# A change to a kernel

A Trainium2 kernel in Tile for eight cores. Each change is traced through the code before it is run; then its result is given, and at the end why.

## The inputs

From the reference program:

~~~python
kernel_name = 'mk_decoder_postln_d1_seqx_r4_f5e23c'
~~~

The reference program's inputs, by name, type and shape, before any split over the cores:

~~~text
x: bfloat16 [2, 1024, 256]
ctx_1024: bfloat16 [2, 77, 256]
mask_Bx1xSxS2_fk0: bfloat16 [2, 1, 1024, 77]
L0_attn_Wq: bfloat16 [256, 256]
L0_attn_bq: bfloat16 [256]
L0_attn_Wk: bfloat16 [256, 256]
L0_attn_bk: bfloat16 [256]
L0_attn_Wv: bfloat16 [256, 256]
L0_attn_bv: bfloat16 [256]
L0_attn_Wp: bfloat16 [256, 256]
L0_attn_bp: bfloat16 [256]
L0_xattn_Wq: bfloat16 [256, 256]
L0_xattn_bq: bfloat16 [256]
L0_xattn_Wk: bfloat16 [256, 256]
L0_xattn_bk: bfloat16 [256]
L0_xattn_Wv: bfloat16 [256, 256]
L0_xattn_bv: bfloat16 [256]
L0_xattn_Wo: bfloat16 [256, 256]
L0_xattn_bo: bfloat16 [256]
L0_ffn_Wg: bfloat16 [256, 8]
L0_ffn_W1: bfloat16 [8, 256, 512]
L0_ffn_b1: bfloat16 [8, 512]
L0_ffn_W2: bfloat16 [8, 512, 256]
L0_ffn_b2: bfloat16 [8, 256]
~~~

## The kernel

This version passes the check below.

~~~python
import math
import concourse.bass as bass
import concourse.tile as tile
from concourse import mybir
from concourse.masks import make_identity
from concourse.kernels.custom_comms.mesh import tile_mesh_allgather_device
BF = mybir.dt.bfloat16
F32 = mybir.dt.float32
ALU = mybir.AluOpType
ACTF = mybir.ActivationFunctionType
AX = mybir.AxisListType
PSUM = bass.MemoryType.PSUM
EPS = 1e-5
def input_shard_spec():
    return {
        "x": ("core_a", None, None),
        "ctx_1024": ("core_a", None, None),
        "mask_Bx1xSxS2_fk0": ("core_a", None, ("core_b", "hbm"), None),
    }
def kernel(tc, ins, outs):
    nc = tc.nc
    x, ctx, msk = ins["x"], ins["ctx_1024"], ins["mask_Bx1xSxS2_fk0"]
    out = outs[0]
    from contextlib import ExitStack
    with ExitStack() as es:
        cpool = es.enter_context(tc.tile_pool(name="const", bufs=1))
        wpool = es.enter_context(tc.tile_pool(name="work", bufs=2))
        ppool = es.enter_context(tc.tile_pool(name="pexp", bufs=6))
        scps = es.enter_context(tc.tile_pool(name="scps", bufs=2, space=PSUM))
        mmps = es.enter_context(tc.tile_pool(name="mmps", bufs=3, space=PSUM))
        yps_pool = es.enter_context(tc.tile_pool(name="yps", bufs=1, space=PSUM))
        def ctile(shape, dt, name):
            return cpool.tile(shape, dt, name=name, tag=name)
        def mm_bf(shape, name="tp"):
            return mmps.tile(shape, BF, name=name, tag="mm")
        def mm_f(shape, name="mmf"):
            return mmps.tile(shape, F32, name=name, tag="mm")
        vcopy = nc.vector.tensor_copy
        acopy = nc.scalar.copy
        dummy = ctile([128, 512], BF, "dummy")
        nc.vector.memset(dummy[:].bitcast(mybir.dt.uint32), 0)
        for _ in range(2):
            dps = scps.tile([128, 2, 512], F32, name="sc", tag="sc")
            for i in range(4):
                nc.tensor.matmul(dps[:, i % 2, :], lhsT=dummy[:, 0:128], rhs=dummy[:], start=True, stop=True)
        W = {}
        def loadw(eng, key, name):
            W[name] = ctile([128, 2, 256], BF, "W_" + name)
            eng.dma_start(out=W[name][:], in_=ins[key].rearrange("(ob p) c -> p ob c", p=128))
        xT = ctile([128, 2, 8, 128], BF, "xT")
        for cb in range(2):
            nc.sync.dma_start(out=xT[:, cb].rearrange("p a b -> p (a b)"), in_=x[0][:, cb * 128:(cb + 1) * 128], transpose=True)
        loadw(nc.scalar, "L0_attn_Wk", "k")
        loadw(nc.scalar, "L0_attn_Wq", "q")
        pid = nc.gpsimd.partition_id()
        xo = ctile([128, 2, 256], BF, "xo")
        base = (pid % 4) * 256
        nc.gpsimd.dma_start(out=xo[:], in_=x[0, bass.ds(base, 256), :].rearrange("(p j) c -> p j c", j=2))
        ident = ctile([128, 128], BF, "ident")
        make_identity(nc, ident[:])
        loadw(nc.scalar, "L0_attn_Wv", "v")
        brow = ctile([44, 128], BF, "brow")
        def lb(i, k):
            nc.sync.dma_start(out=brow[2 * i:2 * i + 2, :], in_=ins[k].rearrange("(r p) -> r p", p=128))
        lb(0, "L0_attn_bq")
        lb(1, "L0_attn_bk")
        for i, k in enumerate(["L0_attn_bv", "L0_xattn_bq", "L0_xattn_bk", "L0_xattn_bv"]):
            lb(2 + i, k)
        nc.sync.dma_start(out=brow[12:44, :], in_=ins["L0_ffn_b1"].rearrange("e (hb p) -> (e hb) p", p=128))
        loadw(nc.sync, "L0_attn_Wp", "p")
        for n in "qkvo":
            loadw(nc.sync, "L0_xattn_W" + n, "x" + n)
        ctxs = ctile([77, 256], BF, "ctxs")
        nc.sync.dma_start(out=ctxs[:], in_=ctx[0])
        ms = ctile([128, 2, 77], BF, "ms")
        nc.sync.dma_start(out=ms[:], in_=msk[0, 0].rearrange("(p j) k -> p j k", j=2))
        wg = ctile([128, 2, 8], BF, "wg")
        nc.sync.dma_start(out=wg[:], in_=ins["L0_ffn_Wg"].rearrange("(cb p) e -> p cb e", p=128))
        b2 = ctile([8, 256], BF, "b2")
        nc.sync.dma_start(out=b2[:], in_=ins["L0_ffn_b2"][:, :])
        bpr = ctile([128, 2, 256], BF, "bpr")
        nc.sync.dma_start(out=bpr[:, 0, :], in_=ins["L0_attn_bp"][:].partition_broadcast(128))
        nc.sync.dma_start(out=bpr[:, 1, :], in_=ins["L0_xattn_bo"][:].partition_broadcast(128))
        w1 = [ctile([128, 2, 512], BF, f"w1_{e}") for e in range(8)]
        w2 = [ctile([128, 4, 256], BF, f"w2_{e}") for e in range(8)]
        for e in range(8):
            nc.sync.dma_start(out=w1[e][:], in_=ins["L0_ffn_W1"][e].rearrange("(cb p) h -> p cb h", p=128))
            nc.sync.dma_start(out=w2[e][:], in_=ins["L0_ffn_W2"][e].rearrange("(hb p) d -> p hb d", p=128))
        hmask = ctile([128, 8], BF, "hmask")
        nc.gpsimd.memset(hmask[:], 1.0)
        nc.gpsimd.affine_select(out=hmask[:], in_=hmask[:], pattern=[[-16, 8]], compare_op=ALU.is_ge, fill=0.0, base=0, channel_multiplier=1)
        nc.gpsimd.affine_select(out=hmask[:], in_=hmask[:], pattern=[[16, 8]], compare_op=ALU.is_ge, fill=0.0, base=15, channel_multiplier=-1)
        hmaskf = ctile([128, 8, 128], BF, "hmaskf")
        nc.gpsimd.tensor_copy(hmaskf[:], hmask[:].unsqueeze(2).to_broadcast([128, 8, 128]))
        nhalf = ctile([128, 1], F32, "nhalf")
        nc.gpsimd.memset(nhalf[:], -0.5)
        V = [ctile([128, 16, 17], BF, f"V{j}") for j in range(8)]
        for j in range(8):
            nc.gpsimd.memset(V[j][:, :, 16:17], 1.0)
        def transpose_blocks(dst, srcs, eng, kp=128):
            ps = mm_bf([128, len(srcs), kp + kp % 2])
            for i, s in enumerate(srcs):
                nc.tensor.transpose(ps[:, i, :kp], s, ident[:kp, :kp])
            eng(dst, ps[:, :, :kp])
        def flat(ap):
            return ap.rearrange("p b o -> p (b o)")
        asum, wT = {}, {}
        def prep_T(n, src, eng):
            wT[n] = ctile([128, 2, 2, 128], BF, "wT_" + n)
            transpose_blocks(wT[n][:].rearrange("p a b o -> p (a b) o"),
                             [src[:, ob, cb * 128:(cb + 1) * 128] for cb in range(2) for ob in range(2)], eng)
        def scaled(f):
            return lambda o, i: nc.vector.tensor_scalar(o, i, f, None, ALU.mult)
        def sign_of(n):
            sg = ctile([128, 2, 256], BF, "sg_" + n)
            nc.scalar.activation(sg[:], W[n][:], ACTF.Sign)
            return sg
        def abs_rows(n):
            asum[n] = ctile([128, 2], F32, "asum_" + n)
            nc.vector.tensor_reduce(asum[n][:], W[n][:], op=ALU.add, axis=AX.X, apply_absolute_value=True)
        def scale_rows(n, sg):
            sb = ctile([128, 2, 256], BF, "sb_" + n)
            for ob in range(2):
                nc.vector.tensor_scalar(sb[:, ob], sg[:, ob], asum[n][:, ob:ob + 1], 1.0 / 256.0, ALU.mult, ALU.mult)
            return sb
        sgk = sign_of("k")
        sgq = sign_of("q")
        prep_T("k", sgk, scaled(1.0 / 256.0))
        abs_rows("k")
        xoT = ctile([128, 2, 2, 128], BF, "xoT")
        transpose_blocks(xoT[:].rearrange("p a b o -> p (a b) o"),
                         [xo[:, j, cb * 128:(cb + 1) * 128] for cb in range(2) for j in range(2)], vcopy)
        prep_T("q", sgq, scaled(0.25 / 256.0))
        abs_rows("q")
        bT = ctile([128, 44], F32, "bT")
        bTps = mm_bf([128, 4])
        nc.tensor.transpose(bTps[:], brow[0:4, :], ident[:4, :4])
        nc.vector.tensor_scalar(bT[:, 0:2], bTps[:, 0:2], 0.25, None, ALU.mult)
        vcopy(bT[:, 2:4], bTps[:, 2:4])
        KT = [[ctile([128, 512], BF, f"KT{G}{nh}") for nh in range(2)] for G in range(2)]
        def k_proj(G, nh, act):
            ps = mm_f([128, 512])
            for cb in range(2):
                nc.tensor.matmul(ps[:], lhsT=wT["k"][:, cb, G, :], rhs=flat(xT[:, cb, nh * 4:(nh + 1) * 4, :]), start=cb == 0, stop=cb == 1)
            if act:
                nc.scalar.activation(KT[G][nh][:], ps[:], ACTF.Identity, scale=asum["k"][:, G:G + 1], bias=bT[:, 2 + G:3 + G])
            else:
                nc.vector.tensor_scalar(KT[G][nh][:], ps[:], asum["k"][:, G:G + 1], bT[:, 2 + G:3 + G], ALU.mult, ALU.add)
        Qb = [[None, None], [None, None]]
        qts = {}
        def q_proj(G):
            ps = mm_f([128, 2, 128])
            for cb in range(2):
                nc.tensor.matmul(ps[:].rearrange("p a b -> p (a b)"), lhsT=wT["q"][:, cb, G, :], rhs=flat(xoT[:, cb]), start=cb == 0, stop=cb == 1)
            qts[G] = ctile([128, 2, 128], BF, f"qt{G}")
            nc.vector.tensor_scalar(qts[G][:], ps[:], asum["q"][:, G:G + 1], bT[:, G:G + 1], ALU.mult, ALU.add)
        def q_mask(G, j):
            Qb[j][G] = ctile([128, 8, 128], BF, f"qblk{j}{G}")
            nc.vector.tensor_tensor(Qb[j][G][:], qts[G][:, j].unsqueeze(1).to_broadcast([128, 8, 128]), hmaskf[:], ALU.mult)
        k_proj(0, 0, True)
        q_proj(0)
        q_mask(0, 0)
        k_proj(0, 1, True)
        def attention(qblk, kT, v, nkb, yps, shift, lag):
            pend = []
            started = []
            def pv():
                P, G, kb = pend.pop(0)
                for h in range(8):
                    nc.tensor.matmul(yps[:, G * 8 + h, :], lhsT=P[:, h, :], rhs=v(kb, G * 8 + h), start=not started, stop=kb == nkb - 1, skip_group_check=True)
                    started.append(1)
            for G in range(2):
                for kb in range(nkb):
                    ps = scps.tile([128, 8, 128], F32, name="sc", tag="sc")
                    for hf in range(2):
                        nc.tensor.matmul(ps[:, hf * 4:(hf + 1) * 4, :], lhsT=kT(G, kb), rhs=qblk[G][:, hf * 4:(hf + 1) * 4, :], start=True, stop=True)
                    P = ppool.tile([128, 8, 128], BF, name="P", tag="P")
                    nc.scalar.activation(P[:], ps[:], ACTF.Exp, bias=-shift)
                    pend.append((P, G, kb))
                    if len(pend) > lag:
                        pv()
                    yield
            while pend:
                pv()
        def self_attention(j):
            t = yps_pool.tile([128, 16, 17], F32, name="yps", tag="yps")
            yps[j] = t
            yield from attention(Qb[j], lambda G, kb: KT[G][kb // 4][:, (kb % 4) * 128:(kb % 4 + 1) * 128], lambda kb, h: V[kb][:, h, :], 8, t, 40.0, 1)
            yield
        yps = [None, None]
        S = {}
        def v_proj(j):
            ps = mm_f([128, 256])
            for cb in range(2):
                nc.tensor.matmul(ps[:], lhsT=xT[:, cb, j, :], rhs=flat(wT["v"][:, cb]), start=cb == 0, stop=cb == 1)
            vcopy(V[j][:, :, 0:16], ps[:].rearrange("p (h d) -> p h d", d=16))
        def side():
            abs_rows("v")
            prep_T("v", scale_rows("v", sign_of("v")), vcopy)
            for j in range(8):
                v_proj(j)
            yield
            q_proj(1)
            q_mask(1, 0)
            k_proj(1, 0, False)
            yield
            k_proj(1, 1, False)
            yield
            q_mask(0, 1)
            q_mask(1, 1)
            yield
        def side2():
            ps = mm_bf([128, 44])
            nc.tensor.transpose(ps[:], brow[:], ident[:44, :44])
            vcopy(bT[:, 4:44], ps[:, 4:44])
            abs_rows("p")
            prep_T("p", scale_rows("p", sign_of("p")), vcopy)
            yield
            for n in ("xk", "xv"):
                prep_T(n, W[n], vcopy)
            yield
            cT = ctile([128, 2, 77], BF, "cT")
            transpose_blocks(cT[:], [ctxs[:, cb * 128:(cb + 1) * 128] for cb in range(2)], vcopy, kp=77)
            K2 = ctile([128, 2, 77], BF, "K2")
            K2b = ctile([128, 2, 8, 77], BF, "K2b")
            for G in range(2):
                ps = mm_f([128, 77])
                for cb in range(2):
                    nc.tensor.matmul(ps[:], lhsT=wT["xk"][:, cb, G, :], rhs=cT[:, cb, :], start=cb == 0, stop=cb == 1)
                nc.vector.tensor_scalar(K2[:, G], ps[:], bT[:, 8 + G:9 + G], 0.25, ALU.add, ALU.mult)
                nc.vector.tensor_tensor(K2b[:, G], K2[:, G].unsqueeze(1).to_broadcast([128, 8, 77]), hmaskf[:, :, :77], ALU.mult)
            S["K2b"] = K2b
            yield
            V2 = ctile([77, 16, 17], BF, "V2")
            nc.gpsimd.memset(V2[:, :, 16:17], 1.0)
            ps = mm_f([77, 256])
            for cb in range(2):
                nc.tensor.matmul(ps[:], lhsT=cT[:, cb, :], rhs=flat(wT["xv"][:, cb]), start=cb == 0, stop=cb == 1)
            vcopy(V2[:, :, 0:16], ps[:].rearrange("p (h d) -> p h d", d=16))
            S["V2"] = V2
            yield
            for n in ("xq", "xo"):
                prep_T(n, W[n], vcopy)
            yield
            biasP = ctile([128, 2, 256], F32, "biasP")
            for i, (bi, wn) in enumerate([(4, "p"), (10, "xo")]):
                bb = ctile([128, 2, 128], BF, f"bb{i}")
                for cb in range(2):
                    nc.vector.tensor_copy(bb[:, cb, :], bT[:, bi + cb:bi + cb + 1].to_broadcast([128, 128]))
                ps = mm_f([128, 256])
                for cb in range(2):
                    nc.tensor.matmul(ps[:], lhsT=bb[:, cb, :], rhs=flat(wT[wn][:, cb]), start=cb == 0, stop=cb == 1)
                nc.vector.tensor_tensor(biasP[:, i, :], ps[:], bpr[:, i, :], ALU.add)
            xr = ctile([128, 2, 256], F32, "xr")
            for jj in range(2):
                nc.gpsimd.tensor_tensor(xr[:, jj], xo[:, jj], biasP[:, 0], ALU.add)
            S["biasP"], S["xr"] = biasP, xr
            yield
            mmin = ctile([128, 2], F32, "mmin")
            nc.vector.tensor_reduce(mmin[:], ms[:], op=ALU.min, axis=AX.X)
            md = ctile([128, 2, 77], F32, "md")
            emq = ctile([128, 2, 77], BF, "emq")
            for jj in range(2):
                nc.vector.tensor_scalar(md[:, jj], ms[:, jj], mmin[:, jj:jj + 1], None, ALU.subtract)
            nc.scalar.activation(emq[:], md[:], ACTF.Exp, scale=-1e6)
            emT = ctile([77, 2, 128], BF, "emT")
            ps = mm_bf([77, 2, 128])
            for jj in range(2):
                nc.tensor.transpose(ps[:, jj, :], emq[:, jj, :], ident[:])
            vcopy(emT[:], ps[:])
            S["emT"] = emT
            yield
        def wt(shape, dt, name, **kw):
            return wpool.tile(shape, dt, name=name, tag=name, **kw)
        def layernorm(z, outs_):
            st = wt([128, 6], F32, "bst")
            nc.vector.bn_stats(st[:], z)
            mv = wt([128, 2], F32, "bmv")
            nc.vector.bn_aggr(mv[:], st[:])
            ve = wt([128, 1], F32, "bve")
            nc.vector.tensor_scalar(ve[:], mv[:, 1:2], EPS, None, ALU.add)
            rs = wt([128, 1], F32, "brs")
            nc.gpsimd.tensor_tensor(rs[:], ve[:], nhalf[:], ALU.pow)
            for o in outs_:
                nc.vector.tensor_scalar(o, z, mv[:, 0:1], rs[:], ALU.subtract, ALU.mult)
        def norm_heads(yp):
            rd = wt([128, 16, 1], F32, "rd")
            nc.vector.reciprocal(rd[:], yp[:, :, 16:17])
            yn = wt([128, 16, 16], BF, "yn")
            nc.vector.tensor_tensor(yn[:], yp[:, :, 0:16], rd[:].to_broadcast([128, 16, 16]), ALU.mult)
            return yn[:].rearrange("p h d -> p (h d)")
        def toT(src, tag):
            t = wt([128, 2, 128], BF, tag)
            transpose_blocks(t[:], [src[:, cb * 128:(cb + 1) * 128] for cb in range(2)], vcopy)
            return t
        x2s, x2Ts, gates, accs = [None] * 2, [None] * 2, [None] * 2, [None] * 2
        def post(j):
            yn = norm_heads(yps[j])
            yield
            yT = toT(yn, "yT")
            yield
            ps = mm_f([128, 256])
            for cb in range(2):
                nc.tensor.matmul(ps[:], lhsT=yT[:, cb, :], rhs=flat(wT["p"][:, cb]), start=cb == 0, stop=cb == 1)
            z = wt([128, 256], F32, "z")
            nc.vector.tensor_tensor(z[:], ps[:], S["xr"][:, j], ALU.add)
            x1 = wt([128, 256], F32, "x1")
            x1b = wt([128, 256], BF, "x1b")
            layernorm(z[:], [x1b[:], x1[:]])
            yield
            yield
            x1T = toT(x1b, "x1T")
            xr1 = wt([128, 256], F32, "xr1")
            nc.gpsimd.tensor_tensor(xr1[:], x1[:], S["biasP"][:, 1], ALU.add)
            yield
            ps = mm_f([128, 2, 128])
            for G in range(2):
                for cb in range(2):
                    nc.tensor.matmul(ps[:, G, :], lhsT=wT["xq"][:, cb, G, :], rhs=x1T[:, cb, :], start=cb == 0 and G == 0, stop=cb == 1, skip_group_check=True)
            q2 = wt([128, 2, 128], BF, "q2")
            nc.vector.tensor_tensor(q2[:], ps[:], bT[:, 6:8].unsqueeze(2).to_broadcast([128, 2, 128]), ALU.add)
            yield
            y2 = mm_f([128, 16, 17], "y2")
            first = True
            for G in range(2):
                sp = scps.tile([128, 8, 128], F32, name="sc", tag="sc")
                for h in range(8):
                    nc.tensor.matmul(sp[:77, h, :], lhsT=S["K2b"][:, G, h, :], rhs=q2[:, G, :], start=h % 4 == 0, stop=True, skip_group_check=True)
                P = ppool.tile([128, 8, 128], BF, name="P", tag="P")
                nc.scalar.activation(P[:77], sp[:77], ACTF.Exp)
                P2 = ppool.tile([128, 8, 128], BF, name="P2", tag="P2", bufs=2)
                nc.vector.tensor_tensor(P2[:77], P[:77], S["emT"][:, j].unsqueeze(1).to_broadcast([77, 8, 128]), ALU.mult)
                for h in range(8):
                    nc.tensor.matmul(y2[:, G * 8 + h, :], lhsT=P2[:77, h, :], rhs=S["V2"][:, G * 8 + h, :], start=first, stop=True, skip_group_check=True)
                    first = False
                yield
            y2n = norm_heads(y2)
            yield
            y2T = toT(y2n, "yT")
            yield
            ps = mm_f([128, 256])
            for cb in range(2):
                nc.tensor.matmul(ps[:], lhsT=y2T[:, cb, :], rhs=flat(wT["xo"][:, cb]), start=cb == 0, stop=cb == 1)
            z2 = wt([128, 256], F32, "z")
            nc.vector.tensor_tensor(z2[:], ps[:], xr1[:], ALU.add)
            x2 = wt([128, 256], F32, "x2")
            x2b = wt([128, 256], BF, "x2b")
            layernorm(z2[:], [x2b[:], x2[:]])
            yield
            yield
            x2T = toT(x2b, "x2T")
            x2Ts[j] = x2T
            yield
            lps = mm_f([128, 8])
            for cb in range(2):
                nc.tensor.matmul(lps[:], lhsT=x2T[:, cb, :], rhs=wg[:, cb, :], start=cb == 0, stop=cb == 1)
            lg = wt([128, 8], F32, "lg")
            vcopy(lg[:], lps[:])
            mx = wt([128, 8], F32, "mx")
            nc.vector.max(out=mx[:], in_=lg[:])
            nm = wt([128, 1], F32, "nm")
            nc.vector.tensor_scalar(nm[:], mx[:, 0:1], -1.0, None, ALU.mult)
            top2 = wt([128, 8], F32, "top2")
            nc.gpsimd.memset(top2[:, 2:8], 3e38)
            vcopy(top2[:, 0:2], mx[:, 0:2])
            rep = wt([128, 8], F32, "rep")
            nc.vector.match_replace(out=rep[:], in_to_replace=top2[:], in_values=lg[:], imm_value=-3e38)
            sel = wt([128, 8], F32, "sel")
            nc.vector.tensor_tensor(sel[:], rep[:], lg[:], ALU.not_equal)
            yield
            pe = wt([128, 8], F32, "pe")
            nc.scalar.activation(pe[:], lg[:], ACTF.Exp, bias=nm[:])
            sp = wt([128, 8], F32, "sp")
            ssum = wt([128, 1], F32, "ssum")
            nc.vector.tensor_tensor(sp[:], pe[:], sel[:], ALU.mult)
            nc.vector.tensor_reduce(ssum[:], sp[:], op=ALU.add, axis=AX.X)
            nc.vector.reciprocal(ssum[:], ssum[:])
            gate = wt([128, 8], F32, "gate")
            nc.vector.tensor_scalar(gate[:], sp[:], ssum[:], None, ALU.mult)
            gateb = wt([128, 8], BF, "gateb")
            vcopy(gateb[:], gate[:])
            gates[j] = gate
            yield
            gps = mm_bf([8, 128])
            nc.tensor.transpose(gps[:], gateb[:], ident[:])
            gT = wt([8, 128], BF, "gT")
            vcopy(gT[:], gps[:])
            bps = mm_f([128, 256])
            nc.tensor.matmul(bps[:], lhsT=gT[:], rhs=b2[:], start=True, stop=True)
            acc = wt([128, 256], F32, f"acc0_{j}")
            nc.vector.tensor_tensor(acc[:], bps[:], x2[:], ALU.add)
            accs[j] = acc
            yield
        def moe(j):
            for e in range(8):
                hps = scps.tile([128, 2, 512], F32, name="sc", tag="sc")
                for b in range(2):
                    for i in range(2):
                        hb = 2 * b + i
                        for cb in range(2):
                            nc.tensor.matmul(hps[:, b, i * 128:(i + 1) * 128], lhsT=w1[e][:, cb, hb * 128:(hb + 1) * 128], rhs=x2Ts[j][:, cb, :],
                                             start=(i == 0 and cb == 0), stop=cb == 1, skip_group_check=True)
                hT = [wt([128, 2, 128], BF, f"hT{b}", bufs=3) for b in range(2)]
                for i in range(2):
                    ba = bT[:, 12 + e * 4 + i:13 + e * 4 + i]
                    bd = bT[:, 14 + e * 4 + i:15 + e * 4 + i]
                    nc.scalar.activation(hT[0][:, i], hps[:, 0, i * 128:(i + 1) * 128], ACTF.Relu, bias=ba)
                    nc.vector.tensor_scalar(hT[1][:, i], hps[:, 1, i * 128:(i + 1) * 128], bd, 0.0, ALU.add, ALU.max)
                yield
                yp = mm_f([128, 256])
                for hb in range(4):
                    nc.tensor.matmul(yp[:], lhsT=hT[hb // 2][:, hb % 2], rhs=w2[e][:, hb, :], start=hb == 0, stop=hb == 3)
                nacc = wt([128, 256], F32, f"acc{(e + 1) % 2}_{j}")
                nc.vector.scalar_tensor_tensor(nacc[:], yp[:], gates[j][:, e:e + 1], accs[j][:], ALU.mult, ALU.add)
                accs[j] = nacc
                yield
        def finish(j):
            o = ctile([128, 256], BF, f"o{j}")
            layernorm(accs[j][:], [o[:]])
            ev = ctile([128, 8, 256], BF, f"every{j}")
            tile_mesh_allgather_device(tc, ev[:], o[:], "R p f -> S p R f", replica_groups=[list(range(8))])
            dst = out.rearrange("b t c -> (b t c)").rearrange("(r p j f) -> p r j f", r=8, p=128, j=2)
            nc.sync.dma_start(out=dst[:, :, j, :], in_=ev[:])
        def run(g):
            for _ in g:
                pass
        def weave(main, other, k=1):
            for _ in main:
                for _ in range(k):
                    next(other, None)
            run(other)
        from itertools import chain as ichain
        weave(self_attention(0), ichain(side(), side2()))
        weave(self_attention(1), post(0))
        weave(post(1), moe(0))
        finish(0)
        run(moe(1))
        finish(1)
~~~

## The check

Each version is built for the chip and then run in the instruction-level simulator with its race detector on. The run must end, and the outputs must be finite and agree with the reference within bounds. A version can fail by a data race, a semaphore race, a deadlock, NaN or inf, wrong values, a read of memory that it has not written, or a refusal by the build. The simulator fills memory that was never written with NaN and refuses most reads of bytes that still belong to an earlier tile. Tile gives a tile its slot at its first write; tiles of one tag take their slots in the order in which the code first writes them, while other ready work may be reordered; a deadlock over slots is found when the kernel is built. The race detector takes semaphore waits and drains, with what follows from them, as order. Queue order serves between TensorE's matmuls and transposes, except in the row-tile case below; on another engine it does not order a compute instruction's write after an earlier compute instruction's read, whatever the distance. It also counts as data races, when nothing orders them, two engines on one PSUM bank and 32-partition quadrant, reads included; two matmuls from different row tiles of one tiling mode into one bank and quadrant; and two Pool instructions in which different Q7 cores both read or both write the same 16 partitions, the cores being counted from each operand's start partition. A wait on an engine's compute instruction covers its earlier compute instructions. Most reads of SBUF or PSUM bytes last written under another tensor's name are refused, padding included.

## Change 1, to the kernel above

~~~diff
--- before.py
+++ after.py
@@ -11,6 +11,8 @@
 AX = mybir.AxisListType
 PSUM = bass.MemoryType.PSUM
 EPS = 1e-5
+SHIFT = 50.0
+SAFE = 1e30
 def input_shard_spec():
     return {
         "x": ("core_a", None, None),
@@ -94,7 +96,7 @@
         nc.gpsimd.tensor_copy(hmaskf[:], hmask[:].unsqueeze(2).to_broadcast([128, 8, 128]))
         nhalf = ctile([128, 1], F32, "nhalf")
         nc.gpsimd.memset(nhalf[:], -0.5)
-        V = [ctile([128, 16, 17], BF, f"V{j}") for j in range(8)]
+        V = [ctile([128, 16, 17], BF, f"Vs{j}") for j in range(8)]
         for j in range(8):
             nc.gpsimd.memset(V[j][:, :, 16:17], 1.0)
         def transpose_blocks(dst, srcs, eng, kp=128):
@@ -152,7 +154,7 @@
             ps = mm_f([128, 2, 128])
             for cb in range(2):
                 nc.tensor.matmul(ps[:].rearrange("p a b -> p (a b)"), lhsT=wT["q"][:, cb, G, :], rhs=flat(xoT[:, cb]), start=cb == 0, stop=cb == 1)
-            qts[G] = ctile([128, 2, 128], BF, f"qt{G}")
+            qts[G] = ctile([128, 2, 128], BF, f"qtG{G}")
             nc.vector.tensor_scalar(qts[G][:], ps[:], asum["q"][:, G:G + 1], bT[:, G:G + 1], ALU.mult, ALU.add)
         def q_mask(G, j):
             Qb[j][G] = ctile([128, 8, 128], BF, f"qblk{j}{G}")
@@ -185,7 +187,7 @@
         def self_attention(j):
             t = yps_pool.tile([128, 16, 17], F32, name="yps", tag="yps")
             yps[j] = t
-            yield from attention(Qb[j], lambda G, kb: KT[G][kb // 4][:, (kb % 4) * 128:(kb % 4 + 1) * 128], lambda kb, h: V[kb][:, h, :], 8, t, 40.0, 1)
+            yield from attention(Qb[j], lambda G, kb: KT[G][kb // 4][:, (kb % 4) * 128:(kb % 4 + 1) * 128], lambda kb, h: V[kb][:, h, :], 8, t, SHIFT, 1)
             yield
         yps = [None, None]
         S = {}
@@ -283,9 +285,15 @@
             nc.gpsimd.tensor_tensor(rs[:], ve[:], nhalf[:], ALU.pow)
             for o in outs_:
                 nc.vector.tensor_scalar(o, z, mv[:, 0:1], rs[:], ALU.subtract, ALU.mult)
-        def norm_heads(yp):
+        def norm_heads(yp, ok=None):
             rd = wt([128, 16, 1], F32, "rd")
             nc.vector.reciprocal(rd[:], yp[:, :, 16:17])
+            if ok is not None:
+                dn = wt([128, 16, 1], F32, "dn")
+                vcopy(dn[:], yp[:, :, 16:17])
+                ds = wt([128, 16, 1], F32, "ds")
+                nc.gpsimd.tensor_tensor(ds[:], dn[:], rd[:], ALU.add)
+                nc.gpsimd.tensor_scalar(ok, ds[:].rearrange("p h o -> p (h o)"), SAFE, None, ALU.is_le)
             yn = wt([128, 16, 16], BF, "yn")
             nc.vector.tensor_tensor(yn[:], yp[:, :, 0:16], rd[:].to_broadcast([128, 16, 16]), ALU.mult)
             return yn[:].rearrange("p h d -> p (h d)")
@@ -294,8 +302,56 @@
             transpose_blocks(t[:], [src[:, cb * 128:(cb + 1) * 128] for cb in range(2)], vcopy)
             return t
         x2s, x2Ts, gates, accs = [None] * 2, [None] * 2, [None] * 2, [None] * 2
-        def post(j):
-            yn = norm_heads(yps[j])
+        def slow_self(j):
+            yn = wt([128, 16, 16], BF, "yn")
+            for h in range(16):
+                G = h // 8
+                sp = scps.tile([128, 2, 512], F32, name="sc", tag="sc")
+                for nh in range(2):
+                    nc.tensor.matmul(sp[:, nh, :], lhsT=Qb[j][G][:, h % 8, :], rhs=KT[G][nh][:], start=True, stop=True)
+                nm = wt([128, 1], F32, "snm")
+                nc.vector.tensor_reduce(nm[:], sp[:], op=ALU.max, axis=AX.XY)
+                nc.vector.tensor_scalar(nm[:], nm[:], -1.0, None, ALU.mult)
+                P = ppool.tile([128, 8, 128], BF, name="P", tag="P")
+                nc.scalar.activation(P[:], sp[:].rearrange("p a (b k) -> p (a b) k", k=128), ACTF.Exp, bias=nm[:])
+                PT = ppool.tile([128, 8, 128], BF, name="P2", tag="P2", bufs=2)
+                for hf in range(2):
+                    transpose_blocks(PT[:, hf * 4:hf * 4 + 4], [P[:, hf * 4 + k, :] for k in range(4)], vcopy)
+                yp = mm_f([128, 17], "syp")
+                for kb in range(8):
+                    nc.tensor.matmul(yp[:], lhsT=PT[:, kb, :], rhs=V[kb][:, h, :], start=kb == 0, stop=kb == 7)
+                rd = wt([128, 1], F32, "srd")
+                nc.vector.reciprocal(rd[:], yp[:, 16:17])
+                nc.vector.tensor_scalar(yn[:, h, :], yp[:, 0:16], rd[:], None, ALU.mult)
+            return yn[:].rearrange("p h d -> p (h d)")
+        def slow_cross(j, q2):
+            mk = wt([128, 77], F32, "smk")
+            nc.vector.tensor_scalar(mk[:], ms[:, j], -1e6, None, ALU.mult)
+            yn = wt([128, 16, 16], BF, "yn")
+            for h in range(16):
+                sp = mm_f([128, 77])
+                nc.tensor.matmul(sp[:], lhsT=q2[:, h // 8, :], rhs=S["K2b"][:, h // 8, h % 8, :], start=True, stop=True)
+                sc = wt([128, 77], F32, "ssc")
+                nc.vector.tensor_tensor(sc[:], sp[:], mk[:], ALU.add)
+                nm = wt([128, 1], F32, "snm")
+                nc.vector.tensor_reduce(nm[:], sc[:], op=ALU.max, axis=AX.X)
+                nc.vector.tensor_scalar(nm[:], nm[:], -1.0, None, ALU.mult)
+                P = wt([128, 77], BF, "sP")
+                nc.scalar.activation(P[:], sc[:], ACTF.Exp, bias=nm[:])
+                PT = wt([77, 128], BF, "sPT")
+                tp = mm_bf([77, 128])
+                nc.tensor.transpose(tp[:], P[:], ident[:])
+                vcopy(PT[:], tp[:])
+                yp = mm_f([128, 17], "syp")
+                nc.tensor.matmul(yp[:], lhsT=PT[:], rhs=S["V2"][:, h, :], start=True, stop=True)
+                rd = wt([128, 1], F32, "srd")
+                nc.vector.reciprocal(rd[:], yp[:, 16:17])
+                nc.vector.tensor_scalar(yn[:, h, :], yp[:, 0:16], rd[:], None, ALU.mult)
+            return yn[:].rearrange("p h d -> p (h d)")
+        def okcol(j, i):
+            return okt[:, 256 + (2 * j + i) * 16:272 + (2 * j + i) * 16]
+        def post(j, slow=False):
+            yn = slow_self(j) if slow else norm_heads(yps[j], okcol(j, 0))
             yield
             yT = toT(yn, "yT")
             yield
@@ -320,22 +376,25 @@
             q2 = wt([128, 2, 128], BF, "q2")
             nc.vector.tensor_tensor(q2[:], ps[:], bT[:, 6:8].unsqueeze(2).to_broadcast([128, 2, 128]), ALU.add)
             yield
-            y2 = mm_f([128, 16, 17], "y2")
-            first = True
-            for G in range(2):
-                sp = scps.tile([128, 8, 128], F32, name="sc", tag="sc")
-                for h in range(8):
-                    nc.tensor.matmul(sp[:77, h, :], lhsT=S["K2b"][:, G, h, :], rhs=q2[:, G, :], start=h % 4 == 0, stop=True, skip_group_check=True)
-                P = ppool.tile([128, 8, 128], BF, name="P", tag="P")
-                nc.scalar.activation(P[:77], sp[:77], ACTF.Exp)
-                P2 = ppool.tile([128, 8, 128], BF, name="P2", tag="P2", bufs=2)
-                nc.vector.tensor_tensor(P2[:77], P[:77], S["emT"][:, j].unsqueeze(1).to_broadcast([77, 8, 128]), ALU.mult)
-                for h in range(8):
-                    nc.tensor.matmul(y2[:, G * 8 + h, :], lhsT=P2[:77, h, :], rhs=S["V2"][:, G * 8 + h, :], start=first, stop=True, skip_group_check=True)
-                    first = False
+            if slow:
+                y2n = slow_cross(j, q2)
+            else:
+                y2 = mm_f([128, 16, 17], "y2")
+                first = True
+                for G in range(2):
+                    sp = scps.tile([128, 8, 128], F32, name="sc", tag="sc")
+                    for h in range(8):
+                        nc.tensor.matmul(sp[:77, h, :], lhsT=S["K2b"][:, G, h, :], rhs=q2[:, G, :], start=h % 4 == 0, stop=True, skip_group_check=True)
+                    P = ppool.tile([128, 8, 128], BF, name="P", tag="P")
+                    nc.scalar.activation(P[:77], sp[:77], ACTF.Exp)
+                    P2 = ppool.tile([128, 8, 128], BF, name="P2", tag="P2", bufs=2)
+                    nc.vector.tensor_tensor(P2[:77], P[:77], S["emT"][:, j].unsqueeze(1).to_broadcast([77, 8, 128]), ALU.mult)
+                    for h in range(8):
+                        nc.tensor.matmul(y2[:, G * 8 + h, :], lhsT=P2[:77, h, :], rhs=S["V2"][:, G * 8 + h, :], start=first, stop=True, skip_group_check=True)
+                        first = False
+                    yield
+                y2n = norm_heads(y2, okcol(j, 1))
                 yield
-            y2n = norm_heads(y2)
-            yield
             y2T = toT(y2n, "yT")
             yield
             ps = mm_f([128, 256])
@@ -414,13 +473,16 @@
                 nc.vector.scalar_tensor_tensor(nacc[:], yp[:], gates[j][:, e:e + 1], accs[j][:], ALU.mult, ALU.add)
                 accs[j] = nacc
                 yield
+        okt = ctile([128, 320], BF, "o0")
+        evs = [ctile([128, 8, 320], BF, "every0"), ctile([128, 8, 256], BF, "every1")]
+        groups = [list(range(8))]
         def finish(j):
-            o = ctile([128, 256], BF, f"o{j}")
-            layernorm(accs[j][:], [o[:]])
-            ev = ctile([128, 8, 256], BF, f"every{j}")
-            tile_mesh_allgather_device(tc, ev[:], o[:], "R p f -> S p R f", replica_groups=[list(range(8))])
+            o = okt if j == 0 else ctile([128, 256], BF, "o1")
+            layernorm(accs[j][:], [o[:, 0:256]])
+            ev = evs[j]
+            tile_mesh_allgather_device(tc, ev[:], o[:], "R p f -> S p R f", replica_groups=groups)
             dst = out.rearrange("b t c -> (b t c)").rearrange("(r p j f) -> p r j f", r=8, p=128, j=2)
-            nc.sync.dma_start(out=dst[:, :, j, :], in_=ev[:])
+            nc.sync.dma_start(out=dst[:, :, j, :], in_=ev[:, :, 0:256])
         def run(g):
             for _ in g:
                 pass
@@ -434,5 +496,19 @@
         weave(self_attention(1), post(0))
         weave(post(1), moe(0))
         finish(0)
+        ones = ctile([128, 1], BF, "ones")
+        nc.vector.memset(ones[:], 1.0)
+        fps = mm_f([1, 512])
+        nc.tensor.matmul(fps[:].rearrange("p (r f) -> p r f", r=8), lhsT=ones[:], rhs=evs[0][:, :, 256:320], start=True, stop=True)
+        cnt = ctile([1, 1], F32, "cnt")
+        nc.vector.tensor_reduce(cnt[:], fps[:], op=ALU.add, axis=AX.X)
+        flag = ctile([1, 1], mybir.dt.int32, "flag")
+        nc.vector.tensor_scalar(flag[:], cnt[:], 128.0 * 512.0, None, ALU.not_equal)
         run(moe(1))
         finish(1)
+        unsafe = nc.values_load(flag[0:1, 0:1], min_val=0, max_val=1)
+        with tc.If(unsafe, preferred_fallthrough_block=False):
+            for j in range(2):
+                run(post(j, slow=True))
+                run(moe(j))
+                finish(j)
~~~

### Trace

1. The hunks, in order.
 - `SHIFT = 50.0` and `SAFE = 1e30` are added.
 - The V tiles get tags `Vs{j}`, and the q tiles get `qtG{G}`.
 - Self-attention uses SHIFT in place of 40.
 - `norm_heads` gains `ok`, with new work tiles `dn` and `ds`, one Vector copy and two Pool operations.
 - `slow_self`, `slow_cross` and `okcol` are new. They use tags sc, P, P2, mm, yn, snm, srd, smk, ssc, sP and sPT.
 - `post` gets a slow branch, and the fast cross block is indented.
 - `okt` is [128,320] under tag o0, and `every0` grows to [128,8,320].
 - `finish` gathers 320 columns for j=0 and stores 256 of them.
 - The tail adds a matmul count, an int32 flag, `values_load` and a `tc.If` holding a second computation.

2. The tag renames. The old list made a tile named `V2` for j=2 in `cpool`, and `side2` makes `ctile([77, 16, 17], BF, "V2")`, so two tiles shared one slot of `bufs=1`. Now `Vs2` and `V2` are separate. Does the slow path need that? `slow_self` reads `V[kb]` after `S["V2"]` has been written, so with one slot the release of V[2] would come after reads in the If while V2 waited for it. The rename removes that cycle. Other collisions among names kept alive longer: KT00..KT11, qblk00..qblk11, K2b, xr and biasP each have one creation. None collide.

3. The shift. exp(s-50) replaces exp(s-40), and numerator and denominator both scale by e^-10, which is 4.5e-5. A score near 0 gives about 2e-22, normal in bf16 and fp32. A row sum over 1024 keys of such scores is near 2e-19, and its reciprocal 5e18. Both are finite, and the quotient is unchanged up to rounding.

4. `ok` columns. `okcol(j, i)` gives 256+(2j+i)*16: 256..272 and 272..288 for j=0, then 288..304 and 304..320 for j=1. Together they fill 256..320 exactly. `okt` is bound before the first `weave` runs a `post`, so the closure resolves. Are all four written before the gather? `weave(post(1), moe(0))` exhausts post(1) before `finish(0)`, and `layernorm(..., [o[:, 0:256]])` fills the rest. The gather's read of `o[:]` therefore finds 320 written columns under the name o0.

5. Legality of the new operations. `vcopy(dn[:], yp[:, :, 16:17])` reads PSUM on Vector. Pool then reads only `dn`, `rd` and `ds`, all SBUF, so the Trainium skill's rule that GpSimd has no PSUM access is kept. `ds` is [128,16,1], flattened to [128,16], matching the 16 columns. The Pool add is followed by a Pool compare on the same 128 partitions, and every operand starts at partition 0, so each core reads what it wrote; Tile also tracks the dependency. Four compares write disjoint columns.

6. The single yps slot. Does the extra reader `dn` hold it too long? The first pv of self_attention(1) is traced at its second main step, because of lag 1. The whole of `norm_heads(yps[0], ...)` is traced after the first main step. The new tile's first write comes after all three readers, and none of those readers depends on the new tile. No slot cycle arises.

7. The flow of the fast path. Each G still yields once, then norm_heads, then a yield. y2 takes one mm slot of three, with the same lifetime plus one small copy. Bank use stays 2×2+3+1 = 8.

8. The gather. `evs[0]` is [128,8,320] and the source is [128,320] in the pattern "R p f -> S p R f", so eight blocks of 640 bytes per partition. The store takes `ev[:, :, 0:256]`, so the `dst` shape [128,8,256] matches for both j. The helper's body is not printed.

9. The flag. `fps` is [1,512] fp32, 2048 bytes, one bank. The rhs is [128,8,64] and the output is viewed as [1,8,64]; `ones` gives one output partition. The sum is 128 × 8 × 64 = 65536 when every ok is 1, exact in fp32, and `128.0 * 512.0` is the same. `not_equal` then yields 0 in int32. PSUM is read by Vector only, after the matmul. Every core gathers the same columns, so all cores take the same branch.

10. Would ok be 1 for the drawn data? Self: dn+1/dn must be at most 1e30, so log dn lies between about -69 and 69 and a row's largest score between roughly -19 and +112. That is a wide band around plausible scores. Cross: the key at the mask minimum has emT = 1, so the denominator is at least exp(score) at that key, of moderate size. The flag should be 0 and the If skipped.

11. The If must still build. In `slow_self`, sp is two banks with each matmul filling one; the max goes over XY to [128,1]; P is viewed [128,8,128]; transposes go four at a time through a 1 KiB mm tile. PT takes P2, with the same shape [128,8,128]. In `slow_cross`, sp [128,77], tp [77,128] and syp [128,17] use three mm slots in turn, each read out by a Vector copy or operation before the next head needs it. q2 and K2b are both bf16 with 128 partitions of contraction; PT and V2 both have 77.

12. Slots inside the If. `finish(1)` makes a second o1 with `bufs=1`; the first o1's only readers are in the earlier gather, so its release precedes. Slow `finish(0)` reuses `okt` and rewrites columns 0..256, with the ok columns still holding data. x2T, acc and gate tags have two slots, and older holders are finished by then. No wait points forward.

13. Rewriting `evs` from peers: could a peer write ev0 while this core's store or count matmul reads it? Only inside the If, which step 10 expects not to run; the helper's ready handshake is not printed. `values_load` takes an int32 SBUF cell written by Vector, which Tile orders.

14. Space. Growth is 128 bytes for okt, 1 KiB for every0, 544 for V2's own slot and under 3 KiB of small work tiles. The constants total roughly 90 KiB, far from the limit.

15. Weighing. No fault appears on the executed path. The riskiest new access is the count matmul over `evs[0][:, :, 256:320]`, closed by step 4's full coverage of okt and Tile's dependency on the gather. What remains open is whether the build accepts a gather inside `tc.If`, an unseen matter. The forecast is a pass.

Verdict before the run: it passes the check (chance of passing: 69 in 100).

### Result

The version passed the check.

## Why change 1 passed

A near version deadlocked:

~~~text
concourse.bass_interp.DeadlockException: Deadlock detected!
Tile V2_493 (needed by I-494, InstMemset from kernel.py::237) is waiting for a slot of tag 'V2' (without tag= or offset=, a tile's tag is its name) of pool 'const' (bufs=1); all of that tag's slots are held by V2_213.
If the tiles on a line above must be live at the same time, raise bufs= for their tag or give some of them another tag.
Core 0, ins I-798, InstMatmult from kernel.py::393 deadlocked waiting for instruction I-494, InstMemset from kernel.py::237 to complete in instruction I-798
[cut]
~~~

From that version to this one:

~~~diff
--- before.py
+++ after.py
@@ -97,5 +97,5 @@
         nhalf = ctile([128, 1], F32, "nhalf")
         nc.gpsimd.memset(nhalf[:], -0.5)
-        V = [ctile([128, 16, 17], BF, f"V{j}") for j in range(8)]
+        V = [ctile([128, 16, 17], BF, f"Vs{j}") for j in range(8)]
         for j in range(8):
             nc.gpsimd.memset(V[j][:, :, 16:17], 1.0)
@@ -155,5 +155,5 @@
             for cb in range(2):
                 nc.tensor.matmul(ps[:].rearrange("p a b -> p (a b)"), lhsT=wT["q"][:, cb, G, :], rhs=flat(xoT[:, cb]), start=cb == 0, stop=cb == 1)
-            qts[G] = ctile([128, 2, 128], BF, f"qt{G}")
+            qts[G] = ctile([128, 2, 128], BF, f"qtG{G}")
             nc.vector.tensor_scalar(qts[G][:], ps[:], asum["q"][:, G:G + 1], bT[:, G:G + 1], ALU.mult, ALU.add)
         def q_mask(G, j):
~~~

The place most likely to break is the slot of tag `V2` in the `const` pool, which has `bufs=1`. `side2` creates `V2 = ctile([77, 16, 17], BF, "V2")`, and the old list `f"V{j}"` also gave self-attention's V[2] that tag.

Change 1 makes `slow_self` read `V[kb]` inside `tc.If`, traced after `post`, `moe` and `finish`. V[2] therefore keeps its slot until the If. Yet `post`'s matmuls read `S["V2"]`, and the If's work comes after what needs them. The wait closes on itself.

The near version's message shows this: `V2_493` waits for the slot held by `V2_213`, and the matmul I-798 waits for memset I-494. Counted from the hunk headers, line 237 is the memset of `V2` in `side2` and line 393 is `post`'s matmul on `S["V2"]`. With `f"Vs{j}"` each tile has its own slot.

In the kernel before the change the shared tag was harmless. The last reader of V[2] was `self_attention(1)`, which needs nothing from V2, so the slot came free. The deciding rule, one tag sharing `bufs` slots, comes from the code's tags and the message. The near deadlock arises in the build, so nothing would reach a chip.

The trace in hindsight. Step 2 decided it: it found the shared tag, the late read in the If and the rename that removes the cycle, which the near version's message confirms.

False: step 14, "The constants total roughly 90 KiB"; the tiles add to about 103 KiB per partition before padding, still far below the limit.

Steps 8, 13 and 15 leaned on the unprinted gather helper, and step 10 guessed the score range. The result settles that the build accepts a gather inside `tc.If` and that the run had correct values. Whether the If's arm executed is not shown, so the slow path's values are not run as far as the result tells.

To carry over. When a change adds a late read of an early tile, particularly inside an If traced after other work, list every tile sharing its tag in a `bufs=1` pool, generated names such as `f"V{j}"` included. Check that none is needed before that read.
